# A change to a kernel

A Trainium2 kernel in Tile. Each change is traced through the code before it is run; then its result is given, and at the end why.

## The kernel

This version passes the check below. Parts that the changes do not touch are left out, as marked.

~~~python
import math
from contextlib import ExitStack
import concourse.bass as bass
import concourse.tile as tile
from concourse import mybir
# ... lines 6 to 11 stand in the diff
ALU = mybir.AluOpType
AX = mybir.AxisListType
PSUM = bass.MemoryType.PSUM
P = 128
PACK = 8
BITS = 4
MAXQ = 15
# ... lines 19 to 45 stand in the diff
    D = wo.shape[0]
    INTER = g_qw.shape[1]
    NTOK = B * S
    TB = 512
    NB = NTOK // TB
    TPB = TB // P
    KC = H // P
    FC = (INTER + P - 1) // P
    NCB = (INTER + CB - 1) // CB
    FPB = CB // P
    QT = S // P
    BPS = S // TB
# ... lines 58 to 74 stand in the diff
        w = min(CB, INTER - n * CB)
        for kc in range(KC):
# ... lines 77 to 83 stand in the diff
    bo_sb = const.tile([P, H], F32, tag="bo", name="bo_sb")
    bqk_sb = const.tile([P, 2], F32, tag="bqk", name="bqk_sb")
    bv_sb = const.tile([P, D], F32, tag="bv", name="bv_sb")
    def norm_t(blk):
        mv = small.tile([P, TPB, 2], F32, tag="mv", name=f"mv_{blk}")
        for i in range(TPB):
            st = small.tile([P, 6], F32, tag="st", name=f"st_{blk}_{i}")
            nc.vector.bn_stats(st, xt[blk * TPB + i])
            nc.vector.bn_aggr(mv[:, i, :], st)
        ve = small.tile([P, TPB], F32, tag="ve", name=f"ve_{blk}")
        nc.vector.tensor_scalar(ve, mv[:, :, 1], EPS, None, ALU.add)
        sd = small.tile([P, TPB], F32, tag="sd", name=f"sd_{blk}")
        nc.scalar.activation(sd, ve, AF.Sqrt)
        r0 = small.tile([P, TPB], F32, tag="r0", name=f"r0_{blk}")
        nc.vector.reciprocal(r0, sd)
        t = small.tile([P, TPB], F32, tag="t", name=f"t_{blk}")
        nc.vector.tensor_mul(t, r0, r0)
        nc.vector.tensor_mul(t, t, ve)
        nc.vector.tensor_scalar(t, t, -0.5, 1.5, ALU.mult, ALU.add)
        r = small.tile([P, TPB], F32, tag="r", name=f"r_{blk}")
        nc.vector.tensor_mul(r, r0, t)
        xnT = xnp.tile([P, KC, TB], F32, tag="xnT", name=f"xnT_{blk}")
        for i in range(TPB):
            xn = xnp.tile([P, H], F32, tag="xn", name=f"xn_{blk}_{i}")
            nc.vector.tensor_scalar(
                xn, xt[blk * TPB + i], mv[:, i, 0:1], r[:, i : i + 1], ALU.subtract, ALU.mult
            )
            pt = ps_tr.tile([P, KC, P], F32, tag="tr", name=f"pt_{blk}_{i}")
            for kc in range(KC):
                nc.tensor.transpose(pt[:, kc, :], xn[:, kc * P : (kc + 1) * P], ident)
            nc.vector.tensor_copy(xnT[:, :, i * P : (i + 1) * P], pt)
        return xnT
    def gate_up(blk, xnT, dq=None):
        for fc in range(FC):
            w = fw(fc)
            n, c = fc // FPB, (fc % FPB) * P
            gu = ps_mm.tile([P, 2 * TB], F32, tag="mm", name=f"gu_{blk}_{fc}")
            for half, wt in ((0, wg), (1, wu)):
                for kc in range(KC):
                    nc.tensor.matmul(
                        gu[:w, half * TB : (half + 1) * TB],
                        wt[kc, n][:, c : c + w],
                        xnT[:, kc, :],
                        start=(kc == 0),
                        stop=(kc == KC - 1),
                    )
                if dq is not None:
                    dq(fc, half)
            sg = xnp.tile([P, TB], F32, tag="sg", name=f"sg_{blk}_{fc}")
            nc.scalar.activation(sg[:w], gu[:w, 0:TB], AF.Silu)
            nc.vector.tensor_mul(hT[fc][:w], sg[:w], gu[:w, TB : 2 * TB])
    def down(blk, store):
        for i in range(TPB):
            t = blk * TPB + i
            po = ps_acc.tile([P, H], F32, tag="acc", name=f"po_{blk}_{i}")
            for fc in range(FC):
                w = fw(fc)
                nc.tensor.matmul(
                    po,
                    hT[fc][:w, i * P : (i + 1) * P],
                    wd[fc][:w],
                    start=(fc == 0),
                    stop=(fc == FC - 1),
                )
            nc.vector.scalar_tensor_tensor(xt[t], po, 0.5, xt[t], ALU.mult, ALU.add)
            if store:
                nc.sync.dma_start(of[t * P : (t + 1) * P, :], xt[t])
# ... lines 151 to 163 stand in the diff
            gno = prep.tile([NP, 1], I32, tag="gno", name="gno")
            gnf = prep.tile([NP, 1], F32, tag="gnf", name="gnf")
            ng = prep.tile([NP, 1], F32, tag="ng", name="ng")
            ng1 = prep.tile([NP, 1], F32, tag="ng1", name="ng1")
            nc.vector.memset(idx, 0)
            nc.vector.memset(qz, 0)
            nc.gpsimd.memset(s_all, 0.0)
            nc.gpsimd.memset(gno, -1)
            nc.gpsimd.memset(ng, float(NG["g"]))
            nc.gpsimd.memset(ng[64:NP], float(NG["d"]))
            for p0, sc, zz, ix in GW.values():
                G, K = sc.shape[0], ix.shape[0]
                nc.sync.dma_start(idx[p0 : p0 + G, :K], ix.partition_broadcast(G))
                nc.sync.dma_start(qz[p0 : p0 + G, : zz.shape[1]], zz)
                nc.sync.dma_start(s_all[p0 : p0 + G, : sc.shape[1]], sc)
                nc.gpsimd.iota(gno[p0 : p0 + G], pattern=[[0, 1]], base=0, channel_multiplier=1)
            nc.vector.tensor_copy(gnf, gno)
            nc.vector.tensor_scalar(ng1, ng, -1.0, None, ALU.add)
            nc.gpsimd.iota(sh, pattern=[[0, 1]], base=0, channel_multiplier=1)
            nc.vector.tensor_scalar(sh, sh, PACK - 1, 2, ALU.bitwise_and, ALU.logical_shift_left)
            nc.vector.tensor_scalar(neg, idx, 0.0, ng, ALU.is_lt, ALU.mult)
            nc.vector.tensor_tensor(oh, idx, neg, ALU.add)
            nc.vector.tensor_scalar(oh, oh, 0.0, ng1, ALU.max, ALU.min)
            nc.vector.tensor_scalar(oh, oh, gnf, None, ALU.is_equal)
            nc.vector.tensor_copy(ohb, oh)
            zi = idx.rearrange("g (c j) -> g c j", j=PACK)
            for j in range(PACK):
                nc.vector.tensor_scalar(
# ... lines 192 to 199 stand in the diff
            qw = qws[which]
            ncol = qw.shape[1]
# ... lines 202 to 215 stand in the diff
            ps = ps_tr.tile([P, CB], F32, tag="tr", name=f"ps_{nm}")
            pz = ps_acc.tile([P, CB], F32, tag="acc", name=f"pz_{nm}")
            krow = slice(kc * P, kc * P + rows)
            nc.tensor.matmul(
                pz[:rows, :w], ohb[p0 : p0 + G, krow], z_all[p0 : p0 + G, c0 : c0 + w], start=True, stop=True
            )
# ... lines 222 to 228 stand in the diff
            return [
                lambda which=which, kc=kc, wt=wt: dequant(which, kc, n * CB, wt[kc, n])
                for which, wt in (("g", wg), ("u", wu))
                for kc in range(KC)
            ]
# ... lines 234 to 241 stand in the diff
            for j, work in enumerate(todo):
                slot = (n - 1) * FPB * 2 + j * FPB * 2 // len(todo)
                slots.setdefault(slot, []).append(work)
        for fc in range(FC):
            slots.setdefault(2 * fc + 1, []).append(lambda fc=fc: dequant("d", fc, 0, wd[fc]))
        def dq_slot(fc, half):
            for work in slots.get(2 * fc + half, []):
                work()
        gate_up(0, xnT, dq_slot)
        nc.sync.dma_start(wqkv_sb, wqkv.rearrange("(kc p) f -> p kc f", p=P))
        nc.sync.dma_start(wo_sb, wo)
        nc.sync.dma_start(bo_sb, bo.partition_broadcast(P))
        nc.sync.dma_start(bv_sb, bqkv[2 * D : 3 * D].partition_broadcast(P))
        nc.sync.dma_start(bqk_sb, bqkv[0 : 2 * D].rearrange("(t p) -> p t", p=P))
    att_x = {}
    for blk in range(NB):
        if blk:
            gate_up(blk, xnT)
        if blk + 1 < NB:
            xnT = norm_t(blk + 1)
        else:
# ... lines 263 to 269 stand in the diff
            for j in range(BPS):
                xa = att_x[b0 + j]
                for nm, col, dst in (("q", 0, qT), ("k", 1, kT)):
                    pq = ps_acc.tile([P, TB], F32, tag="acc", name=f"p{nm}_{b}_{j}")
                    for kc in range(KC):
                        nc.tensor.matmul(
                            pq,
                            wqkv_sb[:, kc, col * D : (col + 1) * D],
                            xa[:, kc, :],
                            start=(kc == 0),
                            stop=(kc == KC - 1),
                        )
                    tt = att.tile([P, TB], F32, tag=f"{nm}{j}", name=f"{nm}T_{b}_{j}")
                    nc.vector.tensor_scalar(tt, pq, bqk_sb[:, col : col + 1], None, ALU.add)
                    dst.append(tt)
                pv = ps_acc.tile([P, TPB, D], F32, tag="acc", name=f"pv_{b}_{j}")
                for i in range(TPB):
                    for kc in range(KC):
                        nc.tensor.matmul(
                            pv[:, i, :],
                            xa[:, kc, i * P : (i + 1) * P],
                            wqkv_sb[:, kc, 2 * D : 3 * D],
                            start=(kc == 0),
                            stop=(kc == KC - 1),
# ... lines 294 to 298 left out
            def scores(i):
                sc = ps_mm.tile([P, S], F32, tag="mm", name=f"sc_{b}_{i}")
# ... lines 301 to 305 left out
                mx = small.tile([P, 1], F32, tag="mx", name=f"mx_{b}_{i}")
                nc.vector.tensor_reduce(mx, sc, AX.X, ALU.max)
                nmx = small.tile([P, 1], F32, tag="nmx", name=f"nmx_{b}_{i}")
                nc.vector.tensor_scalar(nmx, mx, -ISD, None, ALU.mult)
                pr = attp.tile([P, S], F32, tag="pr", name=f"pr_{b}_{i}")
                sm = small.tile([P, 1], F32, tag="sm", name=f"sm_{b}_{i}")
                nc.scalar.activation(pr, sc, AF.Exp, bias=nmx, scale=ISD, accum_out=sm)
                rs = small.tile([P, 1], F32, tag="rs", name=f"rs_{b}_{i}", bufs=QT)
                nc.vector.reciprocal(rs, sm)
                xi = xt[b * QT + i]
                nc.gpsimd.tensor_tensor(xi, xi, bo_sb, ALU.add)
                return pr, rs
            def probs_t(i, pr):
                c = (i % TPB) * P
                for g in range(QT // 4):
                    pt = ps_tr.tile([P, 4, P], F32, tag="tr", name=f"ppt_{b}_{i}_{g}")
                    for kk in range(4):
                        kt = 4 * g + kk
# ... lines 324 to 328 left out
            def attend(j, rss):
                po = ps_acc.tile([P, TB], F32, tag="acc", name=f"pav_{b}_{j}")
                for kt in range(QT):
                    nc.tensor.matmul(
# ... lines 333 to 336 left out
                        stop=(kt == QT - 1),
                    )
                oT = attp.tile([P, TB], F32, tag="oT", name=f"oT_{b}_{j}")
                nc.vector.tensor_copy(oT, po)
                for i in range(TPB):
                    t = b * QT + j * TPB + i
                    pw = ps_acc.tile([P, H], F32, tag="acc", name=f"pw_{b}_{j}_{i}")
                    nc.tensor.matmul(pw, oT[:, i * P : (i + 1) * P], wo_sb, start=True, stop=True)
                    nc.vector.scalar_tensor_tensor(xt[t], pw, rss[i], xt[t], ALU.mult, ALU.add)
            state = {}
            for i in range(QT + 1):
                if i < QT:
                    state[i] = scores(i)
                if i == 2:
                    if b + 1 < B:
                        for j in range(BPS):
                            att_x[b0 + BPS + j] = norm_t(b0 + BPS + j)
                    else:
                        xnT = norm_t(0)
                if i > 0:
                    probs_t(i - 1, state[i - 1][0])
                    if i % TPB == 0:
                        attend(i // TPB - 1, [state[m][1] for m in range(i - TPB, i)])
    for blk in range(NB):
        gate_up(blk, xnT)
# ... lines 362 to 367 stand in the diff
    "L0_ffn_up_qweight", "L0_ffn_up_scales", "L0_ffn_up_qzeros", "L0_ffn_up_g_idx",
    "L0_ffn_down_qweight", "L0_ffn_down_scales", "L0_ffn_down_qzeros", "L0_ffn_down_g_idx",
]
_OUTS = [((2, 1024, 512), "float32")]
def kernel(**inputs):
    import numpy as _np
    import concourse.bacc as _bacc
    import concourse.tile as _tile
    from concourse import mybir as _mybir
    from concourse.bass_utils import run_bass_kernel_spmd as _run
    nc = _bacc.Bacc("TRN2", target_bir_lowering=False, num_devices=1)
    arrays, args = {}, []
    for name in _INS:
        a = _np.ascontiguousarray(inputs[name])
        arrays[f"in_{name}_dram"] = a
        args.append(nc.dram_tensor(f"in_{name}_dram", a.shape, _mybir.dt.from_np(a.dtype), kind="ExternalInput").ap())
    for i, (shape, dtype) in enumerate(_OUTS):
        dt = _mybir.dt.from_np(_np.dtype(dtype))
        args.append(nc.dram_tensor(f"out_{i}_dram", shape, dt, kind="ExternalOutput").ap())
    with _tile.TileContext(nc) as tc:
        macaron_block(tc, *args)
# ... lines 389 to 391 left out
~~~

## The check

Each version is built for the chip and then run in the instruction-level simulator with its race detector on. The run must end, and the outputs must be finite and agree with the reference within bounds. A version can fail by a data race, a semaphore race, a deadlock, NaN or inf, wrong values, a read of memory that it has not written, or a refusal by the build. The simulator fills memory that was never written with NaN and refuses most reads of bytes that still belong to an earlier tile. Tile gives a tile its slot at its first write; tiles of one tag take their slots in the order in which the code first writes them, while other ready work may be reordered; a deadlock over slots is found when the kernel is built.

## Change 1, to the kernel above

~~~diff
--- before.py
+++ after.py
@@ -6,6 +6,7 @@
 from concourse.masks import make_identity
 from concourse._compat import with_exitstack
 F32 = mybir.dt.float32
+F16 = mybir.dt.float16
 BF16 = mybir.dt.bfloat16
 I32 = mybir.dt.int32
 AF = mybir.ActivationFunctionType
@@ -19,27 +20,9 @@
 EPS = 1e-5
 CB = 512
 @with_exitstack
-def macaron_block(
-    ctx: ExitStack,
-    tc: tile.TileContext,
-    x: bass.AP,
-    wqkv: bass.AP,
-    bqkv: bass.AP,
-    wo: bass.AP,
-    bo: bass.AP,
-    g_qw: bass.AP,
-    g_sc: bass.AP,
-    g_qz: bass.AP,
-    g_idx: bass.AP,
-    u_qw: bass.AP,
-    u_sc: bass.AP,
-    u_qz: bass.AP,
-    u_idx: bass.AP,
-    d_qw: bass.AP,
-    d_sc: bass.AP,
-    d_qz: bass.AP,
-    d_idx: bass.AP,
-    out: bass.AP,
+def general_block(
+    ctx: ExitStack, tc, x, wqkv, bqkv, wo, bo, g_qw, g_sc, g_qz, g_idx, u_qw, u_sc, u_qz, u_idx,
+    d_qw, d_sc, d_qz, d_idx, out, xt, ident,
 ):
     nc = tc.nc
     B, S, H = x.shape
@@ -58,17 +41,13 @@
     ISD = 1.0 / math.sqrt(D)
     def fw(fc):
         return min(P, INTER - fc * P)
-    xf = x.flatten_outer_dims()
     of = out.flatten_outer_dims()
-    const = ctx.enter_context(tc.tile_pool(name="const", bufs=1))
-    xnp = ctx.enter_context(tc.tile_pool(name="xnp", bufs=2))
-    small = ctx.enter_context(tc.tile_pool(name="small", bufs=4))
-    ps_mm = ctx.enter_context(tc.tile_pool(name="ps_mm", bufs=2, space=PSUM))
-    ps_acc = ctx.enter_context(tc.tile_pool(name="ps_acc", bufs=2, space=PSUM))
-    ps_tr = ctx.enter_context(tc.tile_pool(name="ps_tr", bufs=2, space=PSUM))
-    ident = const.tile([P, P], F32, tag="ident", name="ident")
-    make_identity(nc, ident)
-    xt = [const.tile([P, H], F32, tag=f"x{i}", name=f"x{i}") for i in range(NTOK // P)]
+    const = ctx.enter_context(tc.tile_pool(name="g_const", bufs=1))
+    xnp = ctx.enter_context(tc.tile_pool(name="g_xnp", bufs=2))
+    small = ctx.enter_context(tc.tile_pool(name="g_small", bufs=4))
+    ps_mm = ctx.enter_context(tc.tile_pool(name="g_ps_mm", bufs=2, space=PSUM))
+    ps_acc = ctx.enter_context(tc.tile_pool(name="g_ps_acc", bufs=2, space=PSUM))
+    ps_tr = ctx.enter_context(tc.tile_pool(name="g_ps_tr", bufs=2, space=PSUM))
     wg = {}
     wu = {}
     for n in range(NCB):
@@ -77,7 +56,9 @@
             wg[kc, n] = const.tile([P, w], F32, tag=f"wg{kc}_{n}", name=f"wg{kc}_{n}")
             wu[kc, n] = const.tile([P, w], F32, tag=f"wu{kc}_{n}", name=f"wu{kc}_{n}")
     wd = [const.tile([P, H], F32, tag=f"wd{fc}", name=f"wd{fc}") for fc in range(FC)]
-    hG = [const.tile([P, 4, TB], F32, tag=f"hG{g}", name=f"hG{g}") for g in range((FC + 3) // 4)]
+    hG = [
+        const.tile([P, min(4, FC - 4 * g), TB], F32, tag=f"hG{g}", name=f"hG{g}") for g in range((FC + 3) // 4)
+    ]
     hT = [hG[fc // 4][:, fc % 4, :] for fc in range(FC)]
     wqkv_sb = const.tile([P, KC, 3 * D], F32, tag="wqkv", name="wqkv_sb")
     wo_sb = const.tile([P, H], F32, tag="wo", name="wo_sb")
@@ -151,13 +132,13 @@
     GW = {"g": (0, g_sc, g_qz, g_idx), "u": (32, u_sc, u_qz, u_idx), "d": (64, d_sc, d_qz, d_idx)}
     NG = {k: v[1].shape[0] for k, v in GW.items()}
     NP = 64 + NG["d"]
-    with tc.tile_pool(name="dqc", bufs=1) as dqc, tc.tile_pool(name="dqp", bufs=2) as dqp:
+    with tc.tile_pool(name="g_dqc", bufs=1) as dqc, tc.tile_pool(name="g_dqp", bufs=2) as dqp:
         s_all = dqc.tile([NP, INTER], F32, tag="s_all", name="s_all")
         z_all = dqc.tile([NP, INTER], BF16, tag="z_all", name="z_all")
         oh = dqc.tile([NP, INTER], F32, tag="oh", name="oh")
         ohb = dqc.tile([NP, INTER], BF16, tag="ohb", name="ohb")
         sh = dqc.tile([P, 1], I32, tag="sh", name="sh")
-        with tc.tile_pool(name="prep", bufs=1) as prep:
+        with tc.tile_pool(name="g_prep", bufs=1) as prep:
             qz = prep.tile([NP, INTER // PACK], I32, tag="qz", name="qz")
             idx = prep.tile([NP, INTER], I32, tag="idx", name="idx")
             neg = prep.tile([NP, INTER], F32, tag="neg", name="neg")
@@ -192,8 +173,6 @@
                     zi[:, :, j], qz, BITS * j, MAXQ, ALU.logical_shift_right, ALU.bitwise_and
                 )
             nc.vector.tensor_scalar(z_all, idx, 1.0, None, ALU.add)
-        for i in range(TPB):
-            nc.sync.dma_start(xt[i], xf[i * P : (i + 1) * P, :])
         qws = {"g": g_qw, "u": u_qw, "d": d_qw}
         def dequant(which, kc, c0, dest):
             p0, G = GW[which][0], NG[which]
@@ -202,14 +181,14 @@
             rows = min(P, qw.shape[0] * PACK - kc * P)
             w = dest.shape[1]
             nm = f"{which}_{kc}_{c0}"
-            raw = dqp.tile([P, CB], I32, tag="raw", name=f"raw_{nm}", bufs=4)
+            raw = dqp.tile([P, CB], I32, tag="raw", name=f"raw_{nm}", bufs=2)
             src = bass.AP(
                 tensor=qw.tensor,
                 offset=qw.offset + kc * (P // PACK) * ncol + c0,
                 ap=[[ncol, rows // PACK], [0, PACK], [1, w]],
             )
             nc.sync.dma_start(raw[:rows, :w], src)
-            q = dqp.tile([P, CB], I32, tag="q", name=f"q_{nm}")
+            q = dqp.tile([P, CB], I32, tag="q", name=f"q_{nm}", bufs=1)
             nc.vector.tensor_scalar(
                 q[:rows, :w], raw[:rows, :w], sh[:rows], MAXQ, ALU.logical_shift_right, ALU.bitwise_and
             )
@@ -222,7 +201,7 @@
             nc.tensor.matmul(
                 ps[:rows, :w], oh[p0 : p0 + G, krow], s_all[p0 : p0 + G, c0 : c0 + w], start=True, stop=True
             )
-            qd = dqp.tile([P, CB], F32, tag="qd", name=f"qd_{nm}")
+            qd = dqp.tile([P, CB], F32, tag="qd", name=f"qd_{nm}", bufs=1)
             nc.vector.tensor_tensor(qd[:rows, :w], q[:rows, :w], pz[:rows, :w], ALU.subtract)
             nc.vector.tensor_tensor(dest[:rows], qd[:rows, :w], ps[:rows, :w], ALU.mult)
         def col_block(n):
@@ -234,8 +213,6 @@
         for work in col_block(0):
             work()
         xnT = norm_t(0)
-        for i in range(TPB, NTOK // P):
-            nc.sync.dma_start(xt[i], xf[i * P : (i + 1) * P, :])
         slots = {}
         for n in range(1, NCB):
             todo = col_block(n)
@@ -263,7 +240,7 @@
             for j in range(BPS):
                 att_x[j] = norm_t(j)
         down(blk, False)
-    with tc.tile_pool(name="att", bufs=1) as att, tc.tile_pool(name="attp", bufs=2) as attp:
+    with tc.tile_pool(name="g_att", bufs=1) as att, tc.tile_pool(name="g_attp", bufs=2) as attp:
         for b in range(B):
             b0 = b * BPS
             qT, kT, v = [], [], []
@@ -362,6 +339,527 @@
         if blk + 1 < NB:
             xnT = norm_t(blk + 1)
         down(blk, True)
+SMIN, SMAX = 2.0**-14, 2.0**-6
+XS = 2.0**10
+HS = 2.0
+QS = 2.0**4
+WS = 2.0**10
+OS = 2.0**-24
+LNP = 14 * math.log(2.0)
+class Fast:
+    def __init__(self, tc, ins, out):
+        self.tc, self.nc = tc, tc.nc
+        (self.x, self.wqkv, self.bqkv, self.wo, self.bo, self.g_qw, self.g_sc, self.g_qz, self.g_idx,
+         self.u_qw, self.u_sc, self.u_qz, self.u_idx, self.d_qw, self.d_sc, self.d_qz, self.d_idx) = ins
+        self.out = out
+        self.B, self.S, self.H = self.x.shape
+        self.D = self.wo.shape[0]
+        self.INTER = self.g_qw.shape[1]
+        self.NTOK = self.B * self.S
+        self.KC = self.H // P
+        self.FC = (self.INTER + P - 1) // P
+        self.GD = self.d_sc.shape[0]
+        self.NU = self.NTOK // 512
+        self.blocks = [(0, 256), (256, 512), (768, 512), (1280, self.INTER - 1280)]
+        self.n_act = 0
+    def fw(self, fc):
+        return min(P, self.INTER - fc * P)
+    def before(self, const, ctx):
+        nc, tc = self.nc, self.tc
+        KC, FC, H, INTER, GD = self.KC, self.FC, self.H, self.INTER, self.GD
+        FCP = FC * P
+        xf = self.x.flatten_outer_dims()
+        pre = ctx.enter_context(tc.tile_pool(name="pre", bufs=1))
+        pps = ctx.enter_context(tc.tile_pool(name="pre_ps", bufs=1, space=PSUM))
+        ga = pre.tile([P, 2, KC], I32, name="ga")
+        gd = pre.tile([32, INTER // 32], I32, name="gd")
+        sc = pre.tile([P, 3, INTER * KC // P], F32, name="sc")
+        nc.sync.dma_start(ga[:, 0, :], self.g_idx.rearrange("(p j) -> p j", p=P))
+        nc.sync.dma_start(ga[:, 1, :], self.u_idx.rearrange("(p j) -> p j", p=P))
+        nc.sync.dma_start(gd, self.d_idx.rearrange("(p j) -> p j", p=32))
+        nsc = INTER * KC // P
+        nsd = GD * H // P
+        nc.scalar.dma_start(sc[:, 0, :], self.g_sc.rearrange("g c -> (g c)").rearrange("(p j) -> p j", p=P))
+        nc.scalar.dma_start(sc[:, 1, :], self.u_sc.rearrange("g c -> (g c)").rearrange("(p j) -> p j", p=P))
+        nc.vector.memset(sc[:, 2, :], SMAX)
+        nc.scalar.dma_start(
+            sc[:, 2, 0:nsd], self.d_sc.rearrange("g c -> (g c)").rearrange("(p j) -> p j", p=P)
+        )
+        NP = 64 + GD
+        self.gw = {"g": (0, KC), "u": (32, KC), "d": (64, GD)}
+        s_all = pre.tile([64, FCP], F32, name="s_all")
+        qz = pre.tile([NP, INTER // PACK], I32, name="qz")
+        nc.gpsimd.memset(qz, 0)
+        nc.gpsimd.memset(s_all[:, INTER:FCP], 1.0)
+        for k, s, z in (("g", self.g_sc, self.g_qz), ("u", self.u_sc, self.u_qz), ("d", self.d_sc, self.d_qz)):
+            p0, G = self.gw[k]
+            if k != "d":
+                nc.sync.dma_start(s_all[p0 : p0 + G, :INTER], s)
+            nc.scalar.dma_start(qz[p0 : p0 + G, : z.shape[1]], z)
+        self.xp = [const.tile([P, 2, H], F32, tag=f"x{i}", name=f"x{i}") for i in range(self.NTOK // P // 2)]
+        for i in range(self.NTOK // P):
+            eng = nc.sync if i % 2 == 0 else nc.scalar
+            eng.dma_start(self.xp[i // 2][:, i % 2, :], xf[i * P : (i + 1) * P, :])
+        self.xt = [self.xp[i // 2][:, i % 2, :] for i in range(self.NTOK // P)]
+        self.ident = const.tile([P, P], F32, tag="ident", name="ident")
+        make_identity(nc, self.ident)
+        ea = pre.tile([P, 2, KC], I32, name="ea")
+        ed = pre.tile([32, INTER // 32], I32, name="ed")
+        nc.gpsimd.iota(ea, pattern=[[0, 2], [1, KC]], base=0, channel_multiplier=KC)
+        nc.gpsimd.iota(ed, pattern=[[1, INTER // 32]], base=0, channel_multiplier=INTER // 32)
+        nc.vector.tensor_scalar(ea, ea, 7, None, ALU.logical_shift_right)
+        nc.vector.tensor_scalar(ed, ed, 7, None, ALU.logical_shift_right)
+        bad = pre.tile([P, 4], F32, name="bad")
+        nea = pre.tile([P, 2, KC], F32, name="nea")
+        ned = pre.tile([32, INTER // 32], F32, name="ned")
+        nc.vector.memset(bad, 0.0)
+        nc.vector.tensor_tensor(nea, ga, ea, ALU.not_equal)
+        nc.vector.tensor_tensor(ned, gd, ed, ALU.not_equal)
+        nc.vector.tensor_reduce(bad[:, 0:1], nea, AX.XY, ALU.max)
+        nc.vector.tensor_reduce(bad[:32, 1:2], ned, AX.X, ALU.max)
+        sq = pre.tile([P, 3 * nsc], F32, name="sq")
+        scf = sc.rearrange("p a j -> p (a j)")
+        nc.vector.tensor_tensor(sq, scf, scf, ALU.mult)
+        lim = pre.tile([P, 2], F32, name="lim")
+        nc.vector.tensor_reduce(lim[:, 0:1], sq, AX.X, ALU.min)
+        nc.vector.tensor_reduce(lim[:, 1:2], sq, AX.X, ALU.max)
+        nc.vector.tensor_scalar(bad[:, 2:3], lim[:, 0:1], SMIN * SMIN, None, ALU.is_lt)
+        nc.vector.tensor_scalar(bad[:, 3:4], lim[:, 1:2], SMAX * SMAX, None, ALU.is_gt)
+        b1 = pre.tile([P, 1], F32, name="b1")
+        nc.vector.tensor_reduce(b1, bad, AX.X, ALU.max)
+        ones = pre.tile([P, 1], F32, name="ones")
+        nc.gpsimd.memset(ones, 1.0)
+        pf = pps.tile([1, 1], F32, name="pf")
+        nc.tensor.matmul(pf, b1, ones, start=True, stop=True)
+        self.flag = const.tile([1, 1], I32, tag="flag", name="flag")
+        nc.vector.tensor_copy(self.flag, pf)
+        self.sh = const.tile([P, 1], I32, tag="sh", name="sh")
+        nc.gpsimd.iota(self.sh, pattern=[[0, 1]], base=0, channel_multiplier=1)
+        nc.vector.tensor_scalar(self.sh, self.sh, PACK - 1, 2, ALU.bitwise_and, ALU.logical_shift_left)
+        self.z_all = const.tile([NP, INTER], BF16, tag="z_all", name="z_all")
+        zi = pre.tile([NP, INTER // PACK, PACK], I32, name="zi")
+        for j in range(PACK):
+            nc.vector.tensor_scalar(zi[:, :, j], qz, BITS * j, MAXQ, ALU.logical_shift_right, ALU.bitwise_and)
+        nc.vector.tensor_scalar(self.z_all, zi.rearrange("g c j -> g (c j)"), 1.0, None, ALU.add)
+        self.sel = const.tile([NP, GD, P], BF16, tag="sel", name="sel")
+        for p0, G in self.gw.values():
+            nc.scalar.copy(
+                self.sel[p0 : p0 + G, 0:G, :],
+                self.ident[p0 : p0 + G, p0 : p0 + G].unsqueeze(2).to_broadcast([G, G, P]),
+            )
+        pst = pps.tile([P, 2, FC, KC], F32, name="pst")
+        for h, p0 in ((0, 0), (1, 32)):
+            for fc in range(FC):
+                nc.tensor.transpose(
+                    pst[:, h, fc, :],
+                    s_all[p0 : p0 + KC, fc * P : (fc + 1) * P],
+                    self.ident[p0 : p0 + KC, p0 : p0 + KC],
+                )
+        sT = pre.tile([P, 2, FC, KC], F32, name="sT")
+        nc.vector.tensor_copy(sT, pst)
+        self.rho = const.tile([P, 2, FC, KC - 1], F32, tag="rho", name="rho")
+        nc.vector.reciprocal(self.rho, sT[:, :, :, 1:KC])
+        nc.vector.tensor_tensor(self.rho, self.rho, sT[:, :, :, 0 : KC - 1], ALU.mult)
+        self.sF = const.tile([P, 2, FC], F32, tag="sF", name="sF")
+        nc.vector.tensor_scalar(self.sF[:, 0, :], sT[:, 0, :, KC - 1], 1.0 / XS, None, ALU.mult)
+        nc.vector.tensor_scalar(self.sF[:, 1, :], sT[:, 1, :, KC - 1], HS / XS, None, ALU.mult)
+    def norm_t(self, u, tag, xT):
+        nc = self.nc
+        mv = self.small.tile([P, 4, 2], F32, tag="mv", name=f"mv_{tag}")
+        for i in range(4):
+            st = self.small.tile([P, 6], F32, tag="st", name=f"st_{tag}_{i}")
+            nc.vector.bn_stats(st, self.xt[4 * u + i])
+            nc.vector.bn_aggr(mv[:, i, :], st)
+        ve = self.small.tile([P, 4], F32, tag="ve", name=f"ve_{tag}")
+        nc.vector.tensor_scalar(ve, mv[:, :, 1], EPS, None, ALU.add)
+        y = self.small.tile([P, 4], F32, tag="y", name=f"y_{tag}")
+        yi = self.small.tile([P, 4], I32, tag="yi", name=f"yi_{tag}")
+        t = self.small.tile([P, 4], F32, tag="t", name=f"t_{tag}")
+        nc.vector.tensor_scalar(yi, ve.bitcast(I32), 1, None, ALU.logical_shift_right)
+        nc.vector.tensor_scalar(y.bitcast(I32), yi, -1.0, float(0x5F3759DF), ALU.mult, ALU.add)
+        for n in range(3):
+            nc.vector.tensor_tensor(t, y, y, ALU.mult)
+            nc.vector.tensor_tensor(t, t, ve, ALU.mult)
+            nc.vector.tensor_scalar(t, t, -0.5, 1.5, ALU.mult, ALU.add)
+            nc.vector.scalar_tensor_tensor(y, y, XS if n == 2 else 1.0, t, ALU.mult, ALU.mult)
+        for i in range(4):
+            xn = self.ln.tile([P, self.H], F32, tag="xn", name=f"xn_{tag}_{i}")
+            nc.vector.tensor_scalar(
+                xn, self.xt[4 * u + i], mv[:, i, 0:1], y[:, i : i + 1], ALU.subtract, ALU.mult
+            )
+            hl = self.ln.tile([P, 2, self.H], F16, tag="hl", name=f"hl_{tag}_{i}")
+            nc.scalar.copy(hl[:, 0, :], xn)
+            nc.gpsimd.tensor_tensor(hl[:, 1, :], xn, hl[:, 0, :], ALU.subtract)
+            nc.sync.dma_start(
+                xT[:, :, i * P : (i + 1) * P], hl.rearrange("p a c -> p (a c)"), transpose=True
+            )
+    def dequant(self, parts, w, dest, pool):
+        nc = self.nc
+        nm = "_".join(f"{k}{kc}_{c0}" for k, kc, c0 in parts)
+        raw = pool.tile([P, 2, CB], I32, tag="raw", name=f"raw_{nm}", bufs=3)
+        q = pool.tile([P, 2, CB], I32, tag="q", name=f"q_{nm}", bufs=2)
+        pz = self.ps.tile([P, 2, CB], F32, tag="gu", name=f"pz_{nm}")
+        rows = P
+        for j, (k, kc, c0) in enumerate(parts):
+            p0, G = self.gw[k]
+            qw = {"g": self.g_qw, "u": self.u_qw, "d": self.d_qw}[k]
+            ncol = qw.shape[1]
+            rows = min(P, qw.shape[0] * PACK - kc * P)
+            src = bass.AP(
+                tensor=qw.tensor,
+                offset=qw.offset + kc * (P // PACK) * ncol + c0,
+                ap=[[ncol, rows // PACK], [0, PACK], [1, w]],
+            )
+            nc.sync.dma_start(raw[:rows, j, :w], src)
+            nc.tensor.matmul(
+                pz[:rows, j, :w],
+                self.sel[p0 : p0 + G, min(kc, G - 1), :rows],
+                self.z_all[p0 : p0 + G, c0 : c0 + w],
+                start=True,
+                stop=True,
+            )
+        n = len(parts)
+        nc.vector.tensor_scalar(
+            q[:rows, :n, :w], raw[:rows, :n, :w], self.sh[:rows], MAXQ,
+            ALU.logical_shift_right, ALU.bitwise_and,
+        )
+        nc.vector.tensor_tensor(dest[:rows], q[:rows, :n, :w], pz[:rows, :n, :w], ALU.subtract)
+    def after(self, ctx):
+        nc, tc = self.nc, self.tc
+        KC, FC, H, INTER, GD, D = self.KC, self.FC, self.H, self.INTER, self.GD, self.D
+        base = ctx.enter_context(tc.tile_pool(name="base", bufs=1))
+        self.small = ctx.enter_context(tc.tile_pool(name="small", bufs=2))
+        self.ln = ctx.enter_context(tc.tile_pool(name="ln", bufs=3))
+        self.wk = ctx.enter_context(tc.tile_pool(name="wk", bufs=3))
+        self.ps = ctx.enter_context(tc.tile_pool(name="ps", bufs=2, space=PSUM))
+        dram = ctx.enter_context(tc.tile_pool(name="dram", bufs=1, space=bass.MemoryType.DRAM))
+        self.xTp = ctx.enter_context(tc.tile_pool(name="xTp", bufs=4))
+        NU = self.NU
+        def new_xT(nm):
+            return self.xTp.tile([P, 2 * KC, 512], F16, tag="xT", name=f"xT_{nm}")
+        with tc.tile_pool(name="rdp", bufs=1) as rdp:
+            sa = rdp.tile([GD - 1, H], F32, name="sa")
+            sb = rdp.tile([GD - 1, H], F32, name="sb")
+            nc.scalar.dma_start(sa, self.d_sc[0 : GD - 1, :])
+            nc.scalar.dma_start(sb, self.d_sc[1:GD, :])
+            nc.vector.reciprocal(sb, sb)
+            nc.vector.tensor_tensor(sa, sa, sb, ALU.mult)
+            rd_d = dram.tile([GD - 1, H], F32, name="rd_d")
+            nc.scalar.dma_start(rd_d, sa)
+        self.rd = base.tile([P, GD - 1, H], F32, tag="rd", name="rd")
+        nc.scalar.dma_start(self.rd, rd_d.rearrange("g c -> (g c)").partition_broadcast(P))
+        self.sd9 = base.tile([P, H], F32, tag="sd9", name="sd9")
+        nc.scalar.dma_start(self.sd9, self.d_sc[GD - 1, :].partition_broadcast(P))
+        nc.vector.tensor_scalar(self.sd9, self.sd9, 0.5 / HS, None, ALU.mult)
+        self.iw = {}
+        for n, (c0, w) in enumerate(self.blocks):
+            for kc in range(KC):
+                self.iw[kc, n] = base.tile([P, 2, w], F16, tag=f"iw{kc}_{n}", name=f"iw{kc}_{n}")
+        self.iwd2 = [
+            base.tile([P, min(2, FC - f), H], F16, tag=f"iwd{f}", name=f"iwd{f}") for f in range(0, FC, 2)
+        ]
+        self.iwd = [self.iwd2[fc // 2][:, fc % 2, :] for fc in range(FC)]
+        with tc.tile_pool(name="dq", bufs=1) as dq, tc.tile_pool(name="ff1", bufs=1) as ff:
+            self.ff = ff
+            def dq_block(n):
+                c0, w = self.blocks[n]
+                for kc in range(KC):
+                    self.dequant([("g", kc, c0), ("u", kc, c0)], w, self.iw[kc, n], dq)
+            def dq_down(f):
+                self.dequant([("d", fc, 0) for fc in range(f, min(f + 2, FC))], H, self.iwd2[f // 2], dq)
+            xT = {}
+            xT[0] = new_xT("f0")
+            self.norm_t(0, "f0", xT[0])
+            dq_block(0)
+            def extra(fc):
+                if fc in (0, 3, 7):
+                    dq_block({0: 1, 3: 2, 7: 3}[fc])
+                if fc % 2 == 1 and fc + 1 < FC:
+                    dq_down(fc + 1)
+            dq_down(0)
+            for u in range(NU):
+                self.ffn(u, xT[u], "a", extra if u == 0 else None)
+                if u == 0:
+                    self.weights(base)
+                if u + 1 < NU and u + 1 not in xT:
+                    xT[u + 1] = new_xT(f"f{u + 1}")
+                    self.norm_t(u + 1, f"f{u + 1}", xT[u + 1])
+        with tc.tile_pool(name="att", bufs=2) as att:
+            self.att = att
+            for b in range(self.B):
+                xa = []
+                for j in range(2):
+                    t = new_xT(f"a{b}{j}")
+                    self.norm_t(2 * b + j, f"a{b}{j}", t)
+                    xa.append(t)
+                self.attention(b, xa)
+        with tc.tile_pool(name="ff2", bufs=1) as ff:
+            self.ff = ff
+            for u in range(NU):
+                t = new_xT(f"s{u}")
+                self.norm_t(u, f"s{u}", t)
+                self.ffn(u, t, "b", None)
+    def ffn(self, u, xT, ph, extra):
+        nc = self.nc
+        KC, FC, H, GD = self.KC, self.FC, self.H, self.GD
+        pd = []
+        for p in range(2):
+            pd.append(self.ps.tile([P, 2, H], F32, tag="d", name=f"pd_{ph}{u}_{p}"))
+        for fc in range(FC):
+            w = self.fw(fc)
+            n = next(i for i, (c0, cw) in enumerate(self.blocks) if c0 <= fc * P < c0 + cw)
+            c = fc * P - self.blocks[n][0]
+            nm = f"{ph}{u}_{fc}"
+            gu = self.ps.tile([P, 2, 512], F32, tag="gu", name=f"gu_{nm}")
+            for kc in range(KC):
+                for h in range(2):
+                    for part in range(2):
+                        nc.tensor.matmul(
+                            gu[:w, h, :],
+                            self.iw[kc, n][:, h, c : c + w],
+                            xT[:, part * KC + kc, :],
+                            start=(kc == 0 and part == 0),
+                            stop=(part == 1),
+                            skip_group_check=True,
+                        )
+                    if kc < KC - 1:
+                        r = self.rho[:w, h, fc, kc : kc + 1]
+                        if h == 0 or kc == 0:
+                            nc.scalar.mul(gu[:w, h, :], gu[:w, h, :], r)
+                        else:
+                            nc.vector.tensor_scalar(gu[:w, h, :], gu[:w, h, :], r, None, ALU.mult)
+            sg = self.ff.tile([P, 512], F32, tag="sg", name=f"sg_{nm}", bufs=2)
+            nc.scalar.activation(sg[:w], gu[:w, 0, :], AF.Silu, scale=self.sF[:w, 0, fc : fc + 1])
+            hf = self.ff.tile([P, 512], F32, tag="hf", name=f"hf_{nm}", bufs=2)
+            nc.vector.scalar_tensor_tensor(
+                hf[:w], gu[:w, 1, :], self.sF[:w, 1, fc : fc + 1], sg[:w], ALU.mult, ALU.mult
+            )
+            hh = self.ff.tile([P, 2, 512], F16, tag="hh", name=f"hh_{nm}", bufs=4)
+            nc.scalar.copy(hh[:w, 0, :], hf[:w])
+            nc.gpsimd.tensor_tensor(hh[:w, 1, :], hf[:w], hh[:w, 0, :], ALU.subtract)
+            for p in range(2):
+                for t in range(2):
+                    for part in range(2):
+                        nc.tensor.matmul(
+                            pd[p][:, t, :],
+                            hh[:w, part, (2 * p + t) * P : (2 * p + t + 1) * P],
+                            self.iwd[fc][:w],
+                            start=(fc == 0 and part == 0),
+                            stop=(part == 1),
+                            skip_group_check=True,
+                        )
+                if fc < GD - 1:
+                    nc.vector.tensor_tensor(
+                        pd[p], pd[p], self.rd[:, fc, :].unsqueeze(1).to_broadcast([P, 2, H]), ALU.mult
+                    )
+            if extra is not None:
+                extra(fc)
+        of = self.out.flatten_outer_dims()
+        for p in range(2):
+            y = self.wk.tile([P, 2, H], F32, tag="f4", name=f"y_{ph}{u}_{p}")
+            nc.vector.tensor_tensor(y, pd[p], self.sd9.unsqueeze(1).to_broadcast([P, 2, H]), ALU.mult)
+            xp = self.xp[2 * u + p]
+            nc.gpsimd.tensor_tensor(xp, xp, y, ALU.add)
+            if ph == "b":
+                r0 = (4 * u + 2 * p) * P
+                nc.sync.dma_start(of[r0 : r0 + 2 * P, :].rearrange("(t p) c -> p t c", p=P), xp)
+    def weights(self, base):
+        nc, tc = self.nc, self.tc
+        KC, H, D = self.KC, self.H, self.D
+        self.wq = base.tile([P, 2, KC, 3 * D], F16, tag="wq", name="wq")
+        self.woh = base.tile([P, 2, H], F16, tag="woh", name="woh")
+        self.bo_sb = base.tile([P, H], F32, tag="bo", name="bo_sb")
+        self.bqk = base.tile([P, 2], F32, tag="bqk", name="bqk")
+        self.bv = base.tile([P, D], F32, tag="bv", name="bv")
+        self.scl = base.tile([P, 1], F32, tag="scl", name="scl")
+        self.gam = base.tile([P, 1], F32, tag="gam", name="gam")
+        nc.sync.dma_start(self.bo_sb, self.bo.partition_broadcast(P))
+        nc.sync.dma_start(self.bv, self.bqkv[2 * D : 3 * D].partition_broadcast(P))
+        nc.sync.dma_start(self.bqk, self.bqkv[0 : 2 * D].rearrange("(t p) -> p t", p=P))
+        with tc.tile_pool(name="wp", bufs=1) as wp:
+            w32 = wp.tile([P, KC, 3 * D], F32, name="w32")
+            wo32 = wp.tile([P, H], F32, name="wo32")
+            nc.sync.dma_start(w32, self.wqkv.rearrange("(kc p) f -> p kc f", p=P))
+            nc.sync.dma_start(wo32, self.wo)
+            b3 = wp.tile([P, 3], F32, name="b3")
+            nc.sync.dma_start(b3, self.bqkv.rearrange("(t p) -> p t", p=P))
+            wf = w32.rearrange("p k f -> p (k f)")
+            mm = wp.tile([P, 6], F32, name="mm")
+            nc.vector.tensor_reduce(mm[:, 0:1], wf, AX.X, ALU.max)
+            nc.vector.tensor_reduce(mm[:, 1:2], wf, AX.X, ALU.min)
+            nc.vector.tensor_reduce(mm[:, 2:3], b3, AX.X, ALU.max)
+            nc.vector.tensor_reduce(mm[:, 3:4], b3, AX.X, ALU.min)
+            nc.vector.tensor_scalar(mm[:, 2:4], mm[:, 2:4], 1.0 / 512, None, ALU.mult)
+            nc.vector.tensor_reduce(mm[:, 4:5], wo32, AX.X, ALU.max)
+            nc.vector.tensor_reduce(mm[:, 5:6], wo32, AX.X, ALU.min)
+            mn = wp.tile([P, 6], F32, name="mn")
+            nc.vector.tensor_scalar(mn, mm, -1.0, None, ALU.mult)
+            nc.vector.tensor_tensor(mm, mm, mn, ALU.max)
+            m2 = wp.tile([P, 2], F32, name="m2")
+            nc.vector.tensor_reduce(m2[:, 0:1], mm[:, 0:4], AX.X, ALU.max)
+            nc.vector.tensor_reduce(m2[:, 1:2], mm[:, 4:6], AX.X, ALU.max)
+            pm = self.ps.tile([P, 2, 512], F32, tag="d", name="pm")
+            nc.tensor.transpose(pm[:2, 0, 0:P], m2, self.ident)
+            m1 = wp.tile([2, 1], F32, name="m1")
+            nc.vector.tensor_reduce(m1, pm[:2, 0, 0:P], AX.X, ALU.max)
+            nc.vector.tensor_scalar(m1, m1, 2.0**-40, 2.0**40, ALU.max, ALU.min)
+            pw = wp.tile([2, 2], F32, name="pw")
+            nc.vector.tensor_scalar(
+                pw[:, 0:1].bitcast(I32), m1.bitcast(I32), 0x7F800000, None, ALU.bitwise_and
+            )
+            nc.vector.tensor_scalar(
+                pw[:, 1:2].bitcast(I32), pw[:, 0:1].bitcast(I32), -1.0, float(0x7F000000), ALU.mult, ALU.add
+            )
+            dg = wp.tile([2, 2, 2], F32, name="dg")
+            for j in range(2):
+                nc.vector.tensor_scalar(dg[:, j, :], self.ident[:2, :2], pw[:, j : j + 1], None, ALU.mult)
+            on2 = wp.tile([2, P], F32, name="on2")
+            nc.vector.memset(on2, 1.0)
+            nc.tensor.matmul(pm[:, 1, 0:4], on2, dg.rearrange("p a b -> p (a b)"), start=True, stop=True)
+            ms = wp.tile([P, 4], F32, name="ms")
+            nc.vector.tensor_copy(ms, pm[:, 1, 0:4])
+            inv = wp.tile([P, 2], F32, name="inv")
+            nc.vector.tensor_scalar(inv, ms[:, 2:4], WS, None, ALU.mult)
+            wqf = self.wq.rearrange("p a k f -> p a (k f)")
+            nc.scalar.mul(wqf[:, 0, :], wf, inv[:, 0:1])
+            nc.vector.scalar_tensor_tensor(
+                wqf[:, 1, :], wf, inv[:, 0:1], wqf[:, 0, :], ALU.mult, ALU.subtract
+            )
+            nc.scalar.mul(self.woh[:, 0, :], wo32, inv[:, 1:2])
+            nc.vector.scalar_tensor_tensor(
+                self.woh[:, 1, :], wo32, inv[:, 1:2], self.woh[:, 0, :], ALU.mult, ALU.subtract
+            )
+            nc.vector.tensor_scalar(self.bqk, self.bqk, ms[:, 2:3], QS, ALU.mult, ALU.mult)
+            nc.vector.tensor_scalar(self.bv, self.bv, ms[:, 2:3], QS, ALU.mult, ALU.mult)
+            nc.vector.tensor_tensor(self.scl, ms[:, 0:1], ms[:, 0:1], ALU.mult)
+            nc.vector.tensor_scalar(self.scl, self.scl, 1.0 / math.sqrt(D) / QS / QS, None, ALU.mult)
+            nc.vector.tensor_tensor(self.gam, ms[:, 0:1], ms[:, 1:2], ALU.mult)
+            nc.vector.tensor_scalar(self.gam, self.gam, 1.0 / (QS * OS * WS), None, ALU.mult)
+    PARTS = ((0, 0), (0, 1), (1, 0))
+    def attention(self, b, xa):
+        nc = self.nc
+        KC, H, D, S = self.KC, self.H, self.D, self.S
+        QT = S // P
+        sq = QS / (XS * WS)
+        qk = self.xTp.tile([P, 2, 2, S], F16, tag="xT", name=f"qk_{b}")
+        vv = self.xTp.tile([P, 2, QT, D], F16, tag="xT", name=f"vv_{b}")
+        for c in range(2):
+            pq = self.ps.tile([P, 2, 512], F32, tag="d", name=f"pq_{b}_{c}")
+            for kc in range(KC):
+                for a, m in self.PARTS:
+                    for h in range(2):
+                        nc.tensor.matmul(
+                            pq[:, h, :],
+                            self.wq[:, a, kc, c * D : (c + 1) * D],
+                            xa[h][:, m * KC + kc, :],
+                            start=(kc == 0 and a == 0 and m == 0),
+                            stop=(kc == KC - 1 and a == 1),
+                            skip_group_check=True,
+                        )
+            t = self.wk.tile([P, S], F32, tag="f4", name=f"tq_{b}_{c}")
+            nc.vector.tensor_scalar(
+                t, pq.rearrange("p h t -> p (h t)"), sq, self.bqk[:, c : c + 1], ALU.mult, ALU.add
+            )
+            nc.scalar.copy(qk[:, c, 0, :], t)
+            nc.gpsimd.tensor_tensor(qk[:, c, 1, :], t, qk[:, c, 0, :], ALU.subtract)
+        pv = self.ps.tile([P, QT, D], F32, tag="d", name=f"pv_{b}")
+        for i in range(QT):
+            for kc in range(KC):
+                for a, m in self.PARTS:
+                    nc.tensor.matmul(
+                        pv[:, i, :],
+                        xa[i // 4][:, a * KC + kc, (i % 4) * P : (i % 4 + 1) * P],
+                        self.wq[:, m, kc, 2 * D : 3 * D],
+                        start=(kc == 0 and a == 0 and m == 0),
+                        stop=(kc == KC - 1 and a == 1),
+                    )
+        t = self.wk.tile([P, QT, D], F32, tag="f4", name=f"tv_{b}")
+        nc.vector.scalar_tensor_tensor(
+            t, pv, sq, self.bv.unsqueeze(1).to_broadcast([P, QT, D]), ALU.mult, ALU.add
+        )
+        nc.scalar.copy(vv[:, 0], t)
+        nc.gpsimd.tensor_tensor(vv[:, 1], t, vv[:, 0], ALU.subtract)
+        rss = {}
+        pT = {}
+        for i in range(QT):
+            j, c = i // 4, (i % 4) * P
+            if c == 0:
+                pT[j] = self.att.tile([P, 2 * QT, 512], F16, tag="pT", name=f"pT_{b}_{j}")
+            sc = self.ps.tile([P, 2, 512], F32, tag="gu", name=f"sc_{b}_{i}")
+            for a, m in self.PARTS:
+                for h in range(2):
+                    nc.tensor.matmul(
+                        sc[:, h, :],
+                        qk[:, 0, a, i * P : (i + 1) * P],
+                        qk[:, 1, m, h * 512 : (h + 1) * 512],
+                        start=(a == 0 and m == 0),
+                        stop=(a == 1),
+                        skip_group_check=True,
+                    )
+            scf = sc.rearrange("p h t -> p (h t)")
+            mx = self.small.tile([P, 1], F32, tag="mx", name=f"mx_{b}_{i}")
+            nc.vector.tensor_reduce(mx, scf, AX.X, ALU.max)
+            nmx = self.small.tile([P, 1], F32, tag="nmx", name=f"nmx_{b}_{i}")
+            nc.vector.tensor_scalar(nmx, mx, self.scl, -1.0, ALU.mult, ALU.mult)
+            nc.vector.tensor_scalar(nmx, nmx, LNP, None, ALU.add)
+            pr = self.wk.tile([P, S], F32, tag="f4", name=f"pr_{b}_{i}")
+            sm = self.small.tile([P, 1], F32, tag="sm", name=f"sm_{b}_{i}")
+            nc.scalar.activation(pr, scf, AF.Exp, bias=nmx, scale=self.scl, accum_out=sm)
+            rs = self.small.tile([P, 1], F32, tag="rs", name=f"rs_{b}_{i}", bufs=QT)
+            nc.vector.reciprocal(rs, sm)
+            nc.vector.tensor_scalar(rs, rs, self.gam, None, ALU.mult)
+            rss[i] = rs
+            ph = self.att.tile([P, 2, S], F16, tag="ph", name=f"ph_{b}_{i}", bufs=3)
+            nc.scalar.copy(ph[:, 0, :], pr)
+            nc.gpsimd.tensor_tensor(ph[:, 1, :], pr, ph[:, 0, :], ALU.subtract)
+            nc.sync.dma_start(pT[j][:, :, c : c + P], ph.rearrange("p a s -> p (a s)"), transpose=True)
+            xi = self.xt[b * QT + i]
+            nc.gpsimd.tensor_tensor(xi, xi, self.bo_sb, ALU.add)
+        for j in range(2):
+            po = self.ps.tile([P, 2, 512], F32, tag="d", name=f"po_{b}_{j}")
+            for kt in range(QT):
+                for a, m in self.PARTS:
+                    nc.tensor.matmul(
+                        po[:, 0, :],
+                        vv[:, a, kt, :],
+                        pT[j][:, m * QT + kt, :],
+                        start=(kt == 0 and a == 0 and m == 0),
+                        stop=(kt == QT - 1 and a == 1),
+                        skip_group_check=True,
+                    )
+            oh = self.att.tile([P, 2, 512], F16, tag="oh", name=f"oh_{b}_{j}")
+            nc.scalar.activation(oh[:, 0, :], po[:, 0, :], AF.Copy, scale=OS)
+            nc.vector.scalar_tensor_tensor(
+                oh[:, 1, :], po[:, 0, :], OS, oh[:, 0, :], ALU.mult, ALU.subtract
+            )
+            for p in range(2):
+                pw = self.ps.tile([P, 2, 512], F32, tag="d", name=f"pw_{b}_{j}_{p}")
+                for t in range(2):
+                    i = 2 * p + t
+                    for a, m in self.PARTS:
+                        nc.tensor.matmul(
+                            pw[:, t, :],
+                            oh[:, a, i * P : (i + 1) * P],
+                            self.woh[:, m, :],
+                            start=(a == 0 and m == 0),
+                            stop=(a == 1),
+                            skip_group_check=True,
+                        )
+                    xi = self.xt[b * QT + 4 * j + i]
+                    nc.vector.scalar_tensor_tensor(xi, pw[:, t, :], rss[4 * j + i], xi, ALU.mult, ALU.add)
+def macaron_block(tc, *args):
+    nc = tc.nc
+    ins, out = args[:-1], args[-1]
+    with tc.tile_pool(name="const", bufs=1) as const:
+        fast = Fast(tc, ins, out)
+        with ExitStack() as ctx:
+            fast.before(const, ctx)
+        bad = nc.values_load(fast.flag, min_val=0, max_val=P)
+        with tc.If(bad == 0) as cmp:
+            with ExitStack() as ctx:
+                fast.after(ctx)
+        with cmp.Else():
+            general_block(tc, *args, fast.xt, fast.ident)
 _INS = [
     "L0_attn_x", "L0_attn_Wqkv", "L0_attn_bqkv", "L0_attn_Wo", "L0_attn_bo",
     "L0_ffn_gate_qweight", "L0_ffn_gate_scales", "L0_ffn_gate_qzeros", "L0_ffn_gate_g_idx",
~~~

### Trace

1. Hunks in order.
- Adds `F16`.
- Renames the old kernel `general_block`, which now takes `xt` and `ident` as arguments.
- Renames its pools `g_*` and drops its own `ident`, `xt` and x loads.
- `hG` shrinks to `min(4, FC - 4*g)` slices.
- `raw` goes to bufs 2, `q` and `qd` to bufs 1.
- Adds class `Fast`. `before` uses pools `pre`, `pre_ps`, `const`. `after` uses `base`, `small`, `ln`, `wk`, `ps` (tags gu and d, bufs 2), `dram`, `xTp`, `rdp`, `dq`, `ff1`, `wp`, `att`, `ff2`.
- The new `macaron_block` runs `before`, loads `flag`, then runs `after` in `tc.If(bad == 0)` or `general_block` in `Else`.

2. Shapes. B=2, S=1024, H=512, so NTOK=2048, KC=4, NU=4, QT=8. D=128 follows from `wo_sb` [P,H] loaded from `wo`. INTER is not printed. The names `sd9` and `extra` (dq_down at fc+1 = 2..10) fit FC=11, GD=11, and the `rows` logic fits a partial last chunk, as with INTER=1376. That value is assumed where needed: nsc=43, nsd=11·512/128=44.

3. `sc` is [P,3,nsc], and the load is `sc[:, 2, 0:nsd]`. Is nsd ≤ nsc? nsc = INTER·4/128 = INTER/32, nsd = GD·4. With GD=ceil(INTER/128), nsd ≤ nsc holds only when INTER is a multiple of 128.
- INTER=1408: nsc=44=nsd, the slice fits. But then `s_all[:, INTER:FCP]` is an empty memset.
- INTER=1376 with GD=11: the slice 0:44 overruns 43, and the builder would refuse it or clip it into a shape mismatch with the [128,44] source.
- INTER=1376 with GD=10 (floor): nsd=40 fits. This agrees with the name `sd9` for `d_sc[GD-1]`, with `min(kc, G - 1)` in `dequant`, with `if fc < GD - 1`, and with the `memset(sc[:, 2, :], SMAX)` padding.

Step 2 is corrected: GD=10, FC=11, INTER between 1281 and 1407. The slice is in range.

4. The flag. `ed` is index>>7, compared with `gd` by `not_equal`. Indices from 1280 up give ed=10, while valid groups are 0..9. Unless `d_idx` itself holds 10 there (the old code clamps with `ng1`, so out-of-range values are handled), `bad` is non-zero and `Else` runs. The `min(kc, G - 1)` matches the clamp, so an index of k//128 reaching 10 is expected. The scales must also lie in 2^-14..2^-6. The input values are not printed, so the branch taken is open; both are built.

5. First reads in `before`.
- `sq` reads all of `sc`; rows 0 and 1 are loaded in full and row 2 is memset first.
- The `s_all` transposes read partitions 0..3 and 32..35, columns 0..FCP, covered by the DMA plus the memset.
- `qz` is memset whole. `bad` is memset.
- `sel[p0:p0+G, min(kc,G-1), :rows]` lies inside the written `0:G`.
- `pst` is 2·11·4·4=352 bytes, inside one bank.

6. PSUM in `after`: gu [P,2,512] F32 is 2 banks ×2 bufs, d is the same, total 8 banks, with `pre_ps` closed. `pd[p][:, t, :]` is a full bank per t, so each `start=(fc == 0 and part == 0)` clears only its own bank. `pv[:, i, :]` has four groups per bank, run one after another, each finished before the next start. The in-place rescale of `gu` between matmuls keeps the bits set; the Trainium skill page "PSUM — Partial Sum Buffer" states that VectorE and ScalarE writes leave them alone, so accumulation continues onto scaled data as intended.

7. Slots. d holds pd0 and pd1 through one `ffn`; `pm` comes after both are read into `y`. Attention order: pq, pq, pv, po, pw, pw; po is released after `oh`. xT with bufs 4 holds xa0, xa1, qk, vv at once, exactly 4, and the earlier xT[u] are done. The next batch's xa0 waits on xa0's release after pv. pT has two tiles with bufs 2. No cycle forms.

8. Partial chunk in `dq_down(10)`: one part, rows=w(10), dest `iwd2[5]` [P,1,H], read as `iwd[10][:w]`. `dq_down(8)` covers 8 and 9, both full. Weight block 1 (fc 2..5) is dequantized after fc 0, block 2 (fc 6..9) after fc 3, block 3 after fc 7, each before first use. `dq_down(fc+1)` precedes its use at fc+1.

9. SBUF in `after`, per partition, INTER≈1376.
- const: x 32 KiB, ident 0.5, z_all 2.7, sel 10·128·2=2.5, small items about 0.5: 38 KiB.
- base: rd 9·2=18, sd9 2, iw 4·2·1376·2 B=21.5, iwd 11, wq 6, woh 2, bo 2, bv 0.5: 63 KiB.
- ln: (2+2)·3=12. wk: 4·3=12. xTp: 8·4=32. small: about 1.
- The standing total is 158 KiB.
- FFN phase: dq raw 4·3 + q 4·2=20, ff sg 4 + hf 4 + hh 8=16, wp 6+2=8. Sum 202 KiB, about 6 under 208.
- Attention phase: pT 16·2=32, ph 4·3=12, oh 2·2=4, giving 48. Sum 206 KiB, inside 5 KiB of the limit.
- In bytes: const 32768+512+2752+2560+264+88+8=38952, about 39040 padded. base 18432+2048+22016+11264+6144+2048+2048+512+96=64608. ln 12288, wk 12288, xTp 32768, att 49152, small about 900. Total about 211,040 against about 212,800. It fits by about 1.8 KB.
- `Else` keeps the old footprint plus 5.7 KiB of const, less hG 2, raw 4, q 2, qd 2; it shrinks in the dequant phase and grows by 3.7 KiB later, where the old total cannot be formed.

10. Pool nesting. `self.weights(base)` allocates `wq`, `woh` and the rest in `base` while `dq` and `ff1` are open. Tile sizes pools after tracing as far as `extra` style code shows; the Trainium skill does not say. This remains a build risk.

11. Operand legality.
- `nc.sync.dma_start(xT[:, :, i*P:(i+1)*P], hl..., transpose=True)` has a 2-byte dtype, SBUF destination and the SP queue only, meeting the constraints in "DMA: Bandwidth & Descriptors". The destination is 3-D [128,8,128] from a 2-D [128,1024] source; whether the builder takes that form is not printed.
- The `bqk` and `b3` loads are per-element DMAs, of a form the old code already carries for `bqk_sb`, 256 and 384 elements.
- Bitwise ops use I32 in and out. GpSimd operands `xn`, `hl`, `hf`, `hh`, `xp`, `y`, `t`, `pr` are all in SBUF.
- Each VectorE op has at most one PSUM input.
- `tensor_reduce(bad[:, 0:1], nea, AX.XY)` is F32.

12. Range in fp16. `xn`·1024 overflows above |z|=64, but a normalised 512-vector stays below 23. `pr` peaks at 2^14. The sum in `po` is up to 2^14·1024·|v|, scaled by 2^-24, safe. `wq` is at most 2048. `hf` is 2h, bounded by small scales. q = 16·q/m could exceed 65504 only for |q|/m > 4096; a 512-term dot gives about 23 to 100. The rsqrt seed in fp32 loses low bits, and three Newton steps repair that. No inf forms.

13. Algebra. Horner rescale by rho=s_k/s_{k+1}, final sF/XS, is right. Down: rescale for fc<9, chunks 9 and 10 share group 9, then `sd9`·0.5/HS. `gam` = m·mo/(QS·OS·WS), with the 2^14 cancelling through `sm`. `bo` is added once.

14. Weighing. No certain fault was found in the printed lines. Slots, first reads and values close. The open risks are all at build time: the 3-D transposing DMA, the PSUM reads and writes inside open accumulation groups (`skip_group_check=True` covers the matmuls), and an SBUF total within 2 KB of the limit plus the unformed `Else` total. With three such risks in 500 new lines, a refusal by the build is forecast as somewhat more likely than a pass, SBUF space first.

Verdict before the run: the build refuses it (chance of passing: 36 in 100).

### Result

The version failed with a data race.

~~~text
PsumBankConflict: PSUM bank conflict (core 0): PE WRITE(pst_159) and the earlier PE WRITE(pst_159) both use PSUM bank 1, partitions 0-31, and nothing orders them: the earlier instruction is PE instruction #11 and engine PE is only synchronized with PE instructions through #0. PSUM collision: two Tensor Engine matmuls from different row tiles (stationary operands at SBUF partitions 0 and 32, tiling mode 32x128) write the same PSUM bank quadrant (partitions 0-127 and 0-127) without ordering. The PE array runs different row tiles of one tiling mode concurrently; on trn2 this is NRT error 1004 (PSUM_COLLISION) at 4 or more fp32 columns per matmul and silently wrong sums at 1-2 columns.
Prior Instruction I-170 :  PE Matmult out=[dt.float32@pst_159_set+40:[[88, 128], [1, 4]]] in=[dt.float32@ident_107_set:[[128, 4], [1, 4]], dt.float32@s_all_74_set+1280:[[1408, 4], [1, 128]]] start_tensor_calc=True stop_tensor_calc=True is_transpose=True tile_size=(32, 128) tile_position=(0, 0) 
Current Instruction I-171 :  PE Matmult wait:S[DMAHW3_49]>=32 out=[dt.float32@pst_159_set+44:[[88, 128], [1, 4]]] in=[dt.float32@ident_107_set+4128:[[128, 4], [1, 4]], dt.float32@s_all_74_set+45056:[[1408, 4], [1, 128]]] start_tensor_calc=True stop_tensor_calc=True is_transpose=True tile_size=(32, 128) tile_position=(32, 0) 
~~~

## Trying a fix

The message names two transposes into `pst`. The earlier, at offset 40, is `h = 0`, `fc = 10`, with operands at partition 0; the current, at offset 44, is `h = 1`, `fc = 0`, with operands at partition 32. The added lines set `p0` to 0 and 32, so the row tiles are (0, 0) and (32, 0). `pst` holds 88 fp32 per partition, 352 bytes, so both halves lie in one bank and both write all four quadrants. Queue order does not keep row tiles apart, and the only printed wait is on a DMA semaphore. A repair can supply separate banks or a completion wait. One PSUM tile per half supplies banks without a stall. In `Fast.dequant`, `g` and `u` also use two row tiles, but `CB` = 512 puts each `j` in its own bank.

~~~diff
--- before.py
+++ after.py
@@ -448,14 +448,15 @@
                 self.ident[p0 : p0 + G, p0 : p0 + G].unsqueeze(2).to_broadcast([G, G, P]),
             )
-        pst = pps.tile([P, 2, FC, KC], F32, name="pst")
+        pst = [pps.tile([P, FC, KC], F32, tag=f"pst{h}", name=f"pst{h}") for h in range(2)]
         for h, p0 in ((0, 0), (1, 32)):
             for fc in range(FC):
                 nc.tensor.transpose(
-                    pst[:, h, fc, :],
+                    pst[h][:, fc, :],
                     s_all[p0 : p0 + KC, fc * P : (fc + 1) * P],
                     self.ident[p0 : p0 + KC, p0 : p0 + KC],
                 )
         sT = pre.tile([P, 2, FC, KC], F32, name="sT")
-        nc.vector.tensor_copy(sT, pst)
+        for h in range(2):
+            nc.vector.tensor_copy(sT[:, h, :, :], pst[h])
         self.rho = const.tile([P, 2, FC, KC - 1], F32, tag="rho", name="rho")
         nc.vector.reciprocal(self.rho, sT[:, :, :, 1:KC])
~~~

Each row tile now writes its own padded bank, so the named pair cannot meet. `pre_ps` grows from two banks to three of eight and closes before either branch opens its pools. The two copies fill all of `sT` before `rho` and `sF` read it. The build already accepted the rest of the version, SBUF total included. The remaining risk is a hidden fault in the branch that runs, such as the transposing DMAs, the in-place PSUM rescaling or the numeric bounds. Chance of passing: 76 in 100.

The patched version passed the check.

The patched version passes, so the conflict between the two row tiles is gone and no later fault stopped the run; the patched version was not run on a chip. The patch cures the fault: each half writes its own bank and no order is added. It gives up one PSUM bank while `before` runs and splits one copy in two. In the printed code no other pair of different row tiles writes one bank of one tile. The run does not show which branch was taken.

## Why change 1 failed

The rule that decides the case is in the message and in the Trainium skill page "PSUM — Partial Sum Buffer": different row tiles may not access one bank at once, and software must synchronise them. The page reports error 1004 at 4 or more fp32 columns, and these transposes write 4, so a chip would likely raise that error (not run). Before the change, the printed transposes read all 128 partitions, and `ps` and `pz` were separate tiles.

The trace in hindsight. Step 5 stopped short: "`pst` is 2·11·4·4=352 bytes, inside one bank." The count is right, but it was taken as closing the matter, when one bank written by two row tiles with no order between them is the hazard. The same step had noted that the transposes "read partitions 0..3 and 32..35". It never asked which row tile each write came from, or what orders the two.

Step 14 was wrong that the open risks are all at build time, and so was the verdict of a refusal: the result is a data race. It named SBUF space, the 3-D transposing DMA and the PSUM accesses inside open accumulation groups; step 10 had added pool nesting. The patch touches none of those lines, and the patched version passed, so the build refused none of them. Step 6 examined shared PSUM banks in `after` only, and so passed over `pst` in `before`.

To carry over. When a change adds matmuls or transposes whose SBUF operands start at different 32-partition offsets with fewer than 128 rows, list the row tile and PSUM bank of each write. Writes from different row tiles into slices of one PSUM bank can collide unless something orders them.
